# Moving the low-part split of the node features (`XS[:, LO]`) from the Vector engine to GpSimd

A Trainium2 kernel in raw Bass, reviewed for correctness before it was run.

## The reference

~~~python
import numpy as np
import jax
import jax.numpy as jnp
def _softmax(x, axis=-1):
    return jax.nn.softmax(x, axis=axis)
def _gelu(x):
    return jax.nn.gelu(x, approximate=True)
def _silu(x):
    return jax.nn.silu(x)
def _sigmoid(x):
    return jax.nn.sigmoid(x)
def _layernorm(x, axis=-1, eps=1e-05):
    m = jnp.mean(x, axis=axis, keepdims=True)
    v = jnp.var(x, axis=axis, keepdims=True)
    return (x - m) / jnp.sqrt(v + eps)
def _scatter_add(tgt, idx, src, axis=0):
    return tgt.at[idx].add(src)
def _segment_sum(src, seg, n):
    return jax.ops.segment_sum(src, seg, n)
kernel_name = 'mk_gnn_resnorm_d4_gnn_r32_a75adf'
def setup_inputs(seed: int=0):
    np.random.seed(seed)
    _w = jnp.asarray
    def _rec_inputs():
        import jax
        import jax.numpy as jnp
        _gk = jax.random.key(seed)
        x = -6.415e-05 + 1 * jax.random.normal(jax.random.fold_in(_gk, 1), (625, 512), jnp.float32)
        src = jax.random.randint(jax.random.fold_in(_gk, 2), (10000,), 0, 625, jnp.int32)
        dst = jnp.minimum((625 * jax.random.uniform(jax.random.fold_in(_gk, 3), (10000,)) ** 2.0).astype(jnp.int32), 19999)
        _o = jnp.argsort(dst, stable=True)
        src = src[_o]
        dst = dst[_o]
        edge_type_3 = jax.random.randint(jax.random.fold_in(_gk, 13), (10000,), 0, 3, jnp.int32)
        edge_weight1 = -0.00598325 + 0.997157 * jax.random.normal(jax.random.fold_in(_gk, 14), (10000, 1), jnp.float32)
        node_type_3 = jax.random.randint(jax.random.fold_in(_gk, 15), (625,), 0, 3, jnp.int32)
        return (x, src, dst, edge_type_3, edge_weight1, node_type_3)
    x, src, dst, edge_type_3, edge_weight1, node_type_3 = _rec_inputs()
    def _L0_gnn_setup():
        import jax, jax.numpy as jnp
        import numpy as np
        N_NODES = 625
        N_EDGES = 150000
        D_IN = 512
        D_OUT = 512
        N_REL = 3
        N_NT = 3
        key = jax.random.key(seed)
        ks = jax.random.split(key, 8)
        x = jax.random.normal(ks[0], (N_NODES, D_IN), dtype=jnp.float32)
        W_rel = jax.random.normal(ks[1], (N_REL, D_IN, D_OUT), dtype=jnp.float32) * 0.02
        b_rel = jnp.zeros((N_REL, D_OUT), dtype=jnp.float32)
        W_self = jax.random.normal(ks[2], (N_NT, D_IN, D_OUT), dtype=jnp.float32) * 0.02
        b_self = jnp.zeros((N_NT, D_OUT), dtype=jnp.float32)
        edge_src = jax.random.randint(ks[3], (N_EDGES,), 0, N_NODES, dtype=jnp.int32)
        edge_dst = jax.random.randint(ks[4], (N_EDGES,), 0, N_NODES, dtype=jnp.int32)
        edge_type = jax.random.randint(ks[5], (N_EDGES,), 0, N_REL, dtype=jnp.int32)
        node_type = jax.random.randint(ks[6], (N_NODES,), 0, N_NT, dtype=jnp.int32)
        return {'x': x, 'W_rel': W_rel, 'b_rel': b_rel, 'W_self': W_self, 'b_self': b_self, 'edge_src': edge_src, 'edge_dst': edge_dst, 'edge_type': edge_type, 'node_type': node_type}
    _L0_gnn_all = _L0_gnn_setup()
    _L0_gnn_in = {k: v for k, v in _L0_gnn_all.items() if k in ('W_rel', 'b_rel', 'W_self', 'b_self')}
    del _L0_gnn_all
    def _L1_gnn_setup():
        import jax, jax.numpy as jnp
        import numpy as np
        N_NODES = 3125
        N_EDGES = 25600
        D = 512
        L = 3
        LN_EPS = 1e-05
        key = jax.random.key(seed)
        ks = jax.random.split(key, 8)
        x = jax.random.normal(ks[0], (N_NODES, D), dtype=jnp.float32)
        edge_index = jax.random.randint(ks[1], (2, N_EDGES), 0, N_NODES, dtype=jnp.int32)
        scale = 1.0 / np.sqrt(D)
        W_l = jax.random.normal(ks[2], (L, D, D), dtype=jnp.float32) * scale
        W_r = jax.random.normal(ks[3], (L, D, D), dtype=jnp.float32) * scale
        b = jax.random.normal(ks[4], (L, D), dtype=jnp.float32) * 0.01
        ln_g = jnp.ones((L, D), dtype=jnp.float32)
        ln_b = jnp.zeros((L, D), dtype=jnp.float32)
        return {'x': x, 'edge_index': edge_index, 'W_l': W_l, 'W_r': W_r, 'b': b, 'ln_g': ln_g, 'ln_b': ln_b}
    _L1_gnn_all = _L1_gnn_setup()
    _L1_gnn_in = {k: v for k, v in _L1_gnn_all.items() if k in ('W_l', 'W_r', 'b', 'ln_g', 'ln_b')}
    del _L1_gnn_all
    def _L2_gnn_setup():
        import jax, jax.numpy as jnp
        import numpy as np
        N, D, E, L = (625, 512, 5000, 4)
        BN_EPS = 1e-05
        def _gine_layer(x, src, dst, edge_attr, eps, We, be, W1, b1, gamma, beta, W2, b2):
            e = edge_attr @ We + be
            m = jax.nn.relu(x[src] + e)
            agg = jax.ops.segment_sum(m, dst, num_segments=x.shape[0])
            h = ((1.0 + eps) * x + agg) @ W1 + b1
            mu = jnp.mean(h, axis=0)
            var = jnp.mean(jnp.square(h - mu), axis=0)
            h = (h - mu) * jax.lax.rsqrt(var + BN_EPS) * gamma + beta
            h = jax.nn.relu(h)
            return jax.nn.relu(h @ W2 + b2)
        key = jax.random.key(seed)
        ks = jax.random.split(key, 10)
        x = jax.random.normal(ks[0], (N, D), dtype=jnp.float32)
        edge_index = jax.random.randint(ks[1], (2, E), 0, N, dtype=jnp.int64)
        edge_attr = jax.random.normal(ks[2], (E, 1), dtype=jnp.float32)
        s1 = 1.0 / np.sqrt(D)
        params = {'eps': jnp.zeros((L,), jnp.float32), 'We': jax.random.normal(ks[3], (L, 1, D), jnp.float32) * 1.0, 'be': jnp.zeros((L, D), jnp.float32), 'W1': jax.random.normal(ks[4], (L, D, D), jnp.float32) * s1, 'b1': jnp.zeros((L, D), jnp.float32), 'gamma': jnp.ones((L, D), jnp.float32), 'beta': jnp.zeros((L, D), jnp.float32), 'W2': jax.random.normal(ks[5], (L, D, D), jnp.float32) * s1, 'b2': jnp.zeros((L, D), jnp.float32)}
        return {'x': x, 'edge_index': edge_index, 'edge_attr': edge_attr, **params}
    _L2_gnn_all = _L2_gnn_setup()
    _L2_gnn_in = {k: v for k, v in _L2_gnn_all.items() if k in ('eps', 'We', 'be', 'W1', 'b1', 'gamma', 'beta', 'W2', 'b2')}
    del _L2_gnn_all
    def _L3_gnn_setup():
        import jax, jax.numpy as jnp
        import numpy as np
        N_NODES = 10000
        N_EDGES = 5000
        D_IN = 512
        D_OUT = 512
        key = jax.random.key(seed)
        k_x, k_e, k_wl, k_wr = jax.random.split(key, 4)
        x = jax.random.normal(k_x, (N_NODES, D_IN), dtype=jnp.float32)
        edge_index = jax.random.randint(k_e, (2, N_EDGES), 0, N_NODES, dtype=jnp.int64)
        scale = 1.0 / np.sqrt(D_IN)
        W_l = jax.random.normal(k_wl, (D_IN, D_OUT), dtype=jnp.float32) * scale
        W_r = jax.random.normal(k_wr, (D_IN, D_OUT), dtype=jnp.float32) * scale
        b = jnp.zeros((D_OUT,), dtype=jnp.float32)
        return {'x': x, 'edge_index': edge_index, 'W_l': W_l, 'W_r': W_r, 'b': b}
    _L3_gnn_all = _L3_gnn_setup()
    _L3_gnn_in = {k: v for k, v in _L3_gnn_all.items() if k in ('W_l', 'W_r', 'b')}
    del _L3_gnn_all
    return {'x': x, 'src': src, 'dst': dst, 'edge_type_3': edge_type_3, 'edge_weight1': edge_weight1, 'node_type_3': node_type_3, 'L0_gnn_W_rel': _L0_gnn_in['W_rel'], 'L0_gnn_b_rel': _L0_gnn_in['b_rel'], 'L0_gnn_W_self': _L0_gnn_in['W_self'], 'L0_gnn_b_self': _L0_gnn_in['b_self'], 'L1_gnn_W_l': _L1_gnn_in['W_l'], 'L1_gnn_W_r': _L1_gnn_in['W_r'], 'L1_gnn_b': _L1_gnn_in['b'], 'L1_gnn_ln_g': _L1_gnn_in['ln_g'], 'L1_gnn_ln_b': _L1_gnn_in['ln_b'], 'L2_gnn_eps': _L2_gnn_in['eps'], 'L2_gnn_We': _L2_gnn_in['We'], 'L2_gnn_be': _L2_gnn_in['be'], 'L2_gnn_W1': _L2_gnn_in['W1'], 'L2_gnn_b1': _L2_gnn_in['b1'], 'L2_gnn_gamma': _L2_gnn_in['gamma'], 'L2_gnn_beta': _L2_gnn_in['beta'], 'L2_gnn_W2': _L2_gnn_in['W2'], 'L2_gnn_b2': _L2_gnn_in['b2'], 'L3_gnn_W_l': _L3_gnn_in['W_l'], 'L3_gnn_W_r': _L3_gnn_in['W_r'], 'L3_gnn_b': _L3_gnn_in['b']}
def reference(x, src, dst, edge_type_3, edge_weight1, node_type_3, L0_gnn_W_rel, L0_gnn_b_rel, L0_gnn_W_self, L0_gnn_b_self, L1_gnn_W_l, L1_gnn_W_r, L1_gnn_b, L1_gnn_ln_g, L1_gnn_ln_b, L2_gnn_eps, L2_gnn_We, L2_gnn_be, L2_gnn_W1, L2_gnn_b1, L2_gnn_gamma, L2_gnn_beta, L2_gnn_W2, L2_gnn_b2, L3_gnn_W_l, L3_gnn_W_r, L3_gnn_b):
    import jax
    import jax.numpy as jnp
    def _L0_gnn_ref(x, W_rel, b_rel, W_self, b_self, edge_src, edge_dst, edge_type, node_type):
        import jax, jax.numpy as jnp
        import numpy as np
        N_NODES = 625
        N_EDGES = 150000
        D_IN = 512
        D_OUT = 512
        N_REL = 3
        N_NT = 3
        xr = jnp.einsum('nd,rde->rne', x, W_rel)
        msg = xr[edge_type, edge_src] + b_rel[edge_type]
        agg = jax.ops.segment_sum(msg, edge_dst, num_segments=N_NODES)
        xs = jnp.einsum('nd,tde->tne', x, W_self)
        h_self = xs[node_type, jnp.arange(N_NODES)] + b_self[node_type]
        return jax.nn.relu(h_self + agg)
    def _L1_gnn_ref(x, edge_index, W_l, W_r, b, ln_g, ln_b):
        import jax, jax.numpy as jnp
        import numpy as np
        N_NODES = 3125
        N_EDGES = 25600
        D = 512
        L = 3
        LN_EPS = 1e-05
        src = edge_index[0]
        tgt = edge_index[1]
        n = x.shape[0]
        cnt = jax.ops.segment_sum(jnp.ones((src.shape[0],), x.dtype), tgt, num_segments=n)
        inv_cnt = (1.0 / jnp.maximum(cnt, 1.0))[:, None]
        for i in range(W_l.shape[0]):
            x_in = x
            agg = jax.ops.segment_sum(x[src], tgt, num_segments=n) * inv_cnt
            h = agg @ W_l[i].T + x @ W_r[i].T + b[i]
            mu = jnp.mean(h, axis=-1, keepdims=True)
            var = jnp.mean(jnp.square(h - mu), axis=-1, keepdims=True)
            h = (h - mu) * jax.lax.rsqrt(var + LN_EPS) * ln_g[i] + ln_b[i]
            h = jax.nn.relu(h)
            x = h + x_in
        return x
    def _L2_gnn_ref(x, edge_index, edge_attr, eps, We, be, W1, b1, gamma, beta, W2, b2):
        import jax, jax.numpy as jnp
        import numpy as np
        N, D, E, L = (625, 512, 5000, 4)
        BN_EPS = 1e-05
        def _gine_layer(x, src, dst, edge_attr, eps, We, be, W1, b1, gamma, beta, W2, b2):
            e = edge_attr @ We + be
            m = jax.nn.relu(x[src] + e)
            agg = jax.ops.segment_sum(m, dst, num_segments=x.shape[0])
            h = ((1.0 + eps) * x + agg) @ W1 + b1
            mu = jnp.mean(h, axis=0)
            var = jnp.mean(jnp.square(h - mu), axis=0)
            h = (h - mu) * jax.lax.rsqrt(var + BN_EPS) * gamma + beta
            h = jax.nn.relu(h)
            return jax.nn.relu(h @ W2 + b2)
        src, dst = (edge_index[0], edge_index[1])
        for l in range(L):
            x = _gine_layer(x, src, dst, edge_attr, eps[l], We[l], be[l], W1[l], b1[l], gamma[l], beta[l], W2[l], b2[l])
        return x
    def _L3_gnn_ref(x, edge_index, W_l, W_r, b):
        import jax, jax.numpy as jnp
        import numpy as np
        N_NODES = 10000
        N_EDGES = 5000
        D_IN = 512
        D_OUT = 512
        src = edge_index[0]
        dst = edge_index[1]
        n = x.shape[0]
        msg = x[src]
        agg = jax.ops.segment_sum(msg, dst, num_segments=n)
        deg = jax.ops.segment_sum(jnp.ones((src.shape[0],), x.dtype), dst, num_segments=n)
        mean = agg / jnp.maximum(deg, 1.0)[:, None]
        h = mean @ W_l + b + x @ W_r
        return h * jax.nn.sigmoid(h)
    edge_index = jnp.stack([src, dst])
    x = _layernorm(x + _L0_gnn_ref(x, L0_gnn_W_rel, L0_gnn_b_rel, L0_gnn_W_self, L0_gnn_b_self, src, dst, edge_type_3, node_type_3), axis=-1)
    x = _layernorm(x + _L1_gnn_ref(x, edge_index, L1_gnn_W_l, L1_gnn_W_r, L1_gnn_b, L1_gnn_ln_g, L1_gnn_ln_b), axis=-1)
    x = _layernorm(x + _L2_gnn_ref(x, edge_index, edge_weight1, L2_gnn_eps, L2_gnn_We, L2_gnn_be, L2_gnn_W1, L2_gnn_b1, L2_gnn_gamma, L2_gnn_beta, L2_gnn_W2, L2_gnn_b2), axis=-1)
    x = _layernorm(x + _L3_gnn_ref(x, edge_index, L3_gnn_W_l, L3_gnn_W_r, L3_gnn_b), axis=-1)
    return x
_drawn_inputs = setup_inputs
def setup_inputs(seed=0):
    import zlib
    import numpy as np
    out = dict(_drawn_inputs(seed))
    spreads = {'L0_gnn_b_rel': (0.0, 0.1),
     'L0_gnn_b_self': (0.0, 0.1),
     'L1_gnn_ln_g': (1.0, 0.2),
     'L1_gnn_ln_b': (0.0, 0.1),
     'L2_gnn_eps': (0.0, 2.0),
     'L2_gnn_be': (0.0, 0.1),
     'L2_gnn_b1': (0.0, 2.0),
     'L2_gnn_gamma': (1.0, 0.2),
     'L2_gnn_beta': (0.0, 0.1),
     'L2_gnn_b2': (0.0, 0.1),
     'L3_gnn_b': (0.0, 0.1)}
    factors = {'L1_gnn_b': 8.0}
    for name, (base, spread) in spreads.items():
        noise = np.random.default_rng([zlib.crc32(name.encode()), seed]).standard_normal(out[name].shape)
        drawn = base * np.exp(spread * noise) if base else spread * noise
        out[name] = jnp.asarray(drawn.astype(out[name].dtype))
    for name, factor in factors.items():
        out[name] = (out[name] * factor).astype(out[name].dtype)
    return out
~~~

## The kernel before

This version passed the check below.

Parts that the change does not touch are left out, as marked.

~~~python
from contextlib import ExitStack
import numpy as np
import concourse.bass as bass
from concourse import mybir
ALU = mybir.AluOpType
ACT = mybir.ActivationFunctionType
AX_X = mybir.AxisListType.X
F32 = mybir.dt.float32
F16 = mybir.dt.float16
BF16 = mybir.dt.bfloat16
F32R = mybir.dt.float32r
I32 = mybir.dt.int32
P = 128
N = 625
D = 512
E = 10000
NT = -(-N // P)
NP = NT * P
LAST = N - (NT - 1) * P
KT = D // P
HALF = NP // 2
EP = 125
EC = E // EP
RING = 12
GRP = 4
TE = -(-((E - NT) // P + NT) // RING) * RING
PASSES = TE // RING
PACK = 6
BITS = 3
BASE = 1 << BITS
OR = 6
ZR = 4
RECW = 5
HJOBS = ((0, 0), (1, 0), (0, 1), (1, 1), (2, 0), (2, 1), (3, 0), (3, 1))
HBANKS = (0, 1, 2, 3, 4, 7, 5, 6)
HI, LO = 0, 1
THREE = ((HI, HI), (HI, LO), (LO, HI))
LN_EPS = 1e-5
NREL = 3
TRJOBS = NT + 2
NL1 = 3
NL2 = 4
class Chain:
# ... lines 44 to 55 left out
def build(nc, x, src, dst, etype, ew, ntype, weights, b_rel, b_self, b1_l1, ln_g, ln_b,
          eps, we, be, cols, b2, b3, out):
    rec_d = nc.dram_tensor("edge_records", (P * TE, 4), I32).ap()
    xr_d = nc.dram_tensor("rel_rows", (NREL * NP, D), F32).ap()
    xg_d = nc.dram_tensor("gine_rows", (NP, D), F32).ap()
    with ExitStack() as ctx:
        def sb(name, shape, dt=F32):
            return ctx.enter_context(nc.sbuf_tensor(name, shape, dt))
        def sem(name):
            return ctx.enter_context(nc.semaphore(name))
        B = sb("block_in", [P, NT, D])
        X = sb("x_cur", [P, NT, D])
        H = sb("work", [P, NT, D])
        XT = sb("xT", [P, 2, KT, NP], F32R)
        GT = sb("gT", [P, 2, KT, NP], F32R)
        HR = H[:, :, :].rearrange("p t d -> p (t d)").rearrange("p (k n) -> p k n", k=KT)
        AT = sb("adjT", [P, 2, NT, NP], F32R)
        AN = X
        AN_tail = sb("adj_tail", [P, NT, P])
        W = [sb(f"w{i}", [P, 2, KT, D], F32R) for i in range(2)]
        ROW = [sb(f"row{i}", [P, D]) for i in range(6)]
        Z = sb("edge_rows", [P, ZR, D])
        assert ZR == KT
        WS = [sb("w_stage", [P, KT, D]), Z]
        S = [sb(f"onehot_dst{i}", [P, P]) for i in range(ZR)]
        SB = [sb(f"onehot_dst_b{i}", [P, P], BF16) for i in range(OR)]
        OS = [sb(f"onehot_src{i}", [P, NP], BF16) for i in range(OR)]
        RS = sb("records", [P, TE, 4], I32)
# ... lines 84 to 89 left out
        REC = sb("rec_sb", [EP, EC, RECW], I32)
        PAD = RS
# ... lines 92 to 121 left out
        with ExitStack() as ring:
            G = [ring.enter_context(nc.sbuf_tensor(f"gathered{i}", [P, D], F32)) for i in range(RING)]
        XS = sb("x_parts", [P, 2, NT, D], F32R)
        ps = ctx.enter_context(nc.psum_tensor("ps", [P, 8, D], F32))
# ... lines 126 to 143 left out
        w_split = sem("w_split")
        xs_hi = sem("xs_hi")
        xs_made = sem("xs_made")
        row_in = [sem(f"row{i}_in") for i in range(6)]
        dve = sem("dve_chain")
# ... lines 149 to 155 left out
        sp_step = sem("sp_step")
        pool_step = sem("pool_step")
        rec_in = sem("rec_in")
        rec_ok = sem("rec_ok")
# ... lines 160 to 208 left out
        def _(sp):
# ... lines 210 to 248 left out
            for j in (6, 7):
                sp.wait_ge(w_split, j - 1)
                w_load(j)
            with sp.Fori(0, NL1) as l:
                sp.wait_ge(x_made, l * NT + NT)
                sp.sem_inc(sp_step, 1)
                for i, r in ((0, b1_l1), (1, ln_g), (2, ln_b)):
                    sp.dma_start(ROW[i][:, :], r[bass.ds(l, 1), :].broadcast_to([P, D])).then_inc(row_in[i], 16)
                for j in (0, 1):
                    sp.wait_ge(w_split, 2 * l + 7 + j)
                    sp.sem_inc(sp_step, 1)
                    w_load_of(l, 8 + j)
            row_load(3, we[0:1, :])
            row_load(4, be[0:1, :])
            with sp.Fori(0, NL2) as l:
                for n in range(NT):
                    sp.wait_ge(xp_made, l * NT + n + 1)
# ... lines 266 to 268 left out
                sp.wait_ge(we_ok, l + 1)
                sp.sem_inc(sp_step, 1)
                sp.dma_start(ROW[3][:, :], we[bass.ds(l + 1, 1), :].broadcast_to([P, D])).then_inc(row_in[3], 16)
                sp.wait_ge(w_split, 2 * l + 13)
                sp.sem_inc(sp_step, 1)
                w_load_of(l, 14)
                sp.wait_ge(acc_done, l * NT + 2 * NT)
                sp.sem_inc(sp_step, 1)
                w_load_of(l, 15)
            row_load(0, b3)
            for n in range(NT):
                sp.wait_ge(o_made, n + 1)
                rows = P if n < NT - 1 else LAST
                sp.dma_start(out[n * P:n * P + rows, :], H[0:rows, n, :]).then_inc(o_out, 16)
            sp.wait_ge(o_out, 16 * NT)
            sp.wait_ge(row_in[3], 16 * (NL2 + 2))
            sp.wait_ge(row_in[4], 16 * (NL2 + 2))
        @block.gpsimd
        def _(gp):
            gp.memset(tri[:, :], 1.0).then_inc(tri0, 1)
            gp.memset(ident[:, :], 0.0).then_inc(tri0, 1)
            gp.memset(ones[:, :], 1.0).then_inc(consts, 1)
            gp.wait_ge(tri0, 2)
            gp.affine_select(out=tri[:, :], in_=tri[:, :], compare_op=ALU.is_gt, fill=0.0, base=0,
                             pattern=[[1, P]], channel_multiplier=-1).then_inc(consts, 1)
            gp.affine_select(out=ident[:, :], in_=ident[:, :], compare_op=ALU.not_equal, fill=1.0, base=0,
                             pattern=[[-1, P]], channel_multiplier=1).then_inc(consts, 1)
            gp.iota(iota_f[:, :], [[1, P]], base=0, channel_multiplier=0,
                    allow_small_or_imprecise_dtypes=True).then_inc(consts, 1)
            gp.iota(iota_h[:, :], [[1, NP]], base=0, channel_multiplier=0,
                    allow_small_or_imprecise_dtypes=True).then_inc(consts, 1)
            gp.iota(iota_t[:, :], [[1, TE]], base=0, channel_multiplier=0,
                    allow_small_or_imprecise_dtypes=True).then_inc(consts, 1)
            gp.wait_ge(pad_out, 16)
            gp.wait_ge(rec_made, 1)
            for c in range(EC):
                gp.indirect_dma_start(rec_d, bass.IndirectOffsetOnAxis(ap=REC[:, c, 4:5], axis=0),
                                      REC[:, c, 0:4], None).then_inc(scat, 16)
            def gather(table, column, used):
                for t in range(TE):
                    if t % GRP == 0:
                        gp.wait_ge(ring_free, used + t + GRP)
                        gp.sem_inc(pool_step, 1)
                    gp.indirect_dma_start(G[t % RING][:, :], None, table,
                                          bass.IndirectOffsetOnAxis(ap=RS[:, t, column:column + 1], axis=0))\
                        .then_inc(gath[t % RING], 16)
            gp.sem_inc(ring_free, RING)
            gp.wait_ge(rec_in, 16)
            gp.wait_ge(xr_out, 16 * NREL * NT)
            gather(xr_d, 1, 0)
            with gp.Fori(0, NL2) as l:
                gp.wait_ge(xg_out, (l + 1) * (16 * NT))
                gp.sem_inc(pool_step, 1)
                gather(xg_d, 0, l * TE + TE)
        @block.tensor
        def _(pe):
            def transposes(bank, rows, n=None):
                for k in range(KT):
                    mm = pe.transpose(ps[:, bank, k * P:(k + 1) * P], rows[:, k * P:(k + 1) * P], ident[:, :])
                mm.then_inc(tr_done, 1)
            def natural(bank, lt, w, n, first=True, last=True):
                for k in range(KT):
                    for a, b in THREE:
                        mm = pe.matmul(ps[:, bank, :], lt[:, a, k, n * P:(n + 1) * P], w[:, b, k, :],
                                       start=first and k == 0 and (a, b) == THREE[0],
                                       stop=last and k == KT - 1 and (a, b) == THREE[-1])
                return mm
            def zeros(bank, open_):
                return pe.matmul(ps[:, bank, :], zero[:, 0:P], zero[:, :], start=open_, stop=not open_)
            def buckets(i, k):
                word = pe.value_load(packed[0:1, bass.ds(i * (RING // PACK) + k // PACK, 1)],
                                     min_val=0, max_val=BASE ** PACK - 1)
                return [pe.snap((word >> (BITS * m)) & (BASE - 1), min_val=0, max_val=NT - 1) for m in range(PACK)]
            pe.wait_ge(consts, 6)
            pe.wait_ge(tot_made, 1)
            tot = run[:, :, EC - 1]
            pe.matmul(ps[:, 7, 0:NT], tri[:, :], tot, start=True, stop=True)
            pe.matmul(ps[:, 7, NT:2 * NT], ones[:, :], tot, start=True, stop=True).then_inc(pre_made, 1)
            pe.wait_ge(x_in, 16 * NT)
            for n in range(NT):
                transposes(n, B[:, n, :])
            pe.wait_ge(tr_out, NT)
            for q in range(2 * NREL * NT):
                j, n = divmod(q, NT)
                if n == 0:
                    pe.wait_ge(w_split, j + 1)
                if q == 2:
                    pe.wait_ge(pre_read, 1)
                if q >= 8:
                    pe.wait_ge(prod_out, q - 7)
                natural((5 + q) % 8, XT, W[j % 2], n).then_inc(prod_done, 1)
            pe.wait_ge(prod_out, 2 * NREL * NT)
            pe.wait_ge(bucket_made, 1)
            for b in range(7):
                zeros(b, True)
            with pe.Fori(0, PASSES) as i:
                for k in range(RING):
                    if k % PACK == 0:
# ... lines 367 to 377 left out
            for b in range(NT):
                pe.wait_ge(cnt_out, b + 1)
                zeros(b, True)
            with pe.Fori(0, PASSES) as i:
                for k in range(RING):
                    if k % PACK == 0:
# ... lines 384 to 405 left out
            def mean_layer(l, last_x, wcount):
# ... lines 407 to 409 left out
                for a in range(2 * KT):
# ... lines 411 to 415 left out
                    for n in range(NT):
                        if a == 0:
                            pe.wait_ge(xs_made, wcount["xs"] + n + 1)
                        for p, q in THREE:
                            mm = pe.matmul(ps[:, (5, 6, 7, 2, 3, 4, 0, 1)[a], 0:HALF],
                                           XS[:, p, n, f * P:(f + 1) * P],
                                           AT[:, q, n, hf * HALF:(hf + 1) * HALF],
                                           start=n == 0 and (p, q) == THREE[0],
# ... lines 424 to 426 left out
                for n in range(NT):
# ... lines 428 to 436 left out
                    natural((5, 6, 7, 0, 1)[n], GT, W[1], n, first=False).then_inc(prod_done, 1)
            with pe.Fori(0, NL1) as l:
                mean_layer(l, l * NT, {"tr": l * NT + NT, "agg": l * (2 * KT), "w": l * 2 + 6, "xs": l * NT})
            T2 = NT + NL1 * NT
            X2 = NT + NL1 * NT + NT
            with pe.Fori(0, NL2) as l:
                pe.wait_ge(x_made, l * NT + X2)
                for b in range(NT):
                    zeros(b, True)
                with pe.Fori(0, PASSES) as i:
                    for k in range(RING):
                        if k % PACK == 0:
# ... lines 449 to 478 left out
                for k in range(KT):
                    pe.wait_ge(ht_out, l * KT + k + 1)
                    for n in range(NT):
# ... lines 482 to 485 left out
                        if k == KT - 1:
                            mm.then_inc(prod_done, 1)
            mean_layer(NL1, X2 + NL2 * NT,
                       {"tr": T2 + NL2 * NT, "agg": NL1 * 2 * KT, "w": 20, "xs": NT + NL1 * NT})
        @block.scalar
        def _(act):
            def tr_evac(bank, to, n, count):
                act.wait_ge(tr_done, count)
                nc.scalar.copy(to[:, HI, :, n * P:(n + 1) * P],
                               ps[:, bank, :].rearrange("p (k m) -> p k m", k=KT)).then_inc(tr_hi, 1)
            def w_high(j, landed, done):
# ... lines 497 to 499 left out
                for k in range(KT):
                    ins = nc.scalar.copy(W[j % 2][:, HI, k, :], WS[j % 2][:, k, :])
                ins.then_inc(w_hi, 1)
            def x_high(n, count):
                act.wait_ge(x_made, count)
                nc.scalar.copy(XS[:, HI, n, :], X[:, n, :]).then_inc(xs_hi, 1)
            def root(count, n):
                act.wait_ge(ln_var, count)
                nc.scalar.activation(sd[:, n:n + 1], mv[:, n, 1:2], ACT.Sqrt, bias=epst[:, 0:1])\
                    .then_inc(ln_sd, 1)
# ... lines 510 to 525 left out
            def block_end(ln_before, x_before, parts, adj=False):
                for n in range(NT if not adj else TRJOBS):
                    if adj:
                        act.wait_ge(adj_tr, n + 1)
                        to, of = adj_part(HI, n)
                        nc.scalar.copy(to, of).then_inc(adj_hi, 1)
                    if n < NT:
# ... lines 533 to 539 left out
            def mean_layer(tr, agg, landed, done):
# ... lines 541 to 544 left out
                for a in range(2 * KT):
                    f, hf = divmod(a, 2)
                    act.wait_ge(agg_done, agg + a + 1)
                    nc.scalar.copy(GT[:, HI, f, hf * HALF:(hf + 1) * HALF],
                                   ps[:, (5, 6, 7, 2, 3, 4, 0, 1)[a], 0:HALF]).then_inc(agg_hi, 1)
            with act.Fori(0, NL1) as l:
                mean_layer(l * NT + NT, l * (2 * KT), l * 16 + 64, l * NT + 2 * NREL * NT)
                for n in range(NT):
                    root(l * NT + NT + n + 1, n)
                    x_high(n, l * NT + NT + n + 1)
            block_end(NT + NL1 * NT, NT + NL1 * NT, False)
            X2 = NT + NL1 * NT + NT
            T2 = NT + NL1 * NT
            with act.Fori(0, NL2) as l:
                act.wait_ge(row_in[3], l * 16 + 32)
                act.wait_ge(x_made, l * NT + X2)
                nc.scalar.copy(we_psum, ROW[3][:, :]).then_inc(we_ok, 1)
                w_high(0, l * 16 + 112, l * NT + (2 * NREL + NL1) * NT)
                w_high(1, l * 16 + 112, None)
                with act.Fori(0, PASSES) as i:
                    for k in range(RING):
                        act.wait_ge(ring_free, (l * PASSES + i + PASSES + 1) * RING + k + 1)
# ... lines 567 to 573 left out
                def h_high(o):
                    act.wait_ge(ht_norm, l * KT + o + 1)
                    nc.scalar.activation(XT[:, HI, o, :], HR[:, o, :], ACT.Relu).then_inc(ht_hi, 1)
                act.wait_ge(lcol_made, l + 1)
                for a, (o, hf) in enumerate(HJOBS):
# ... lines 579 to 585 left out
                for n in range(NT):
                    act.wait_ge(xp_made, l * NT + NT + n + 1)
                    nc.scalar.activation(X[:, n, :], X[:, n, :], ACT.Relu).then_inc(x_made, 1)
            block_end(NT + NL1 * NT + NT, X2 + NL2 * NT, True)
            mean_layer(T2 + NL2 * NT, NL1 * 2 * KT, 16 * 11, (2 * NREL + NL1 + NL2) * NT)
            for n in range(NT):
                act.wait_ge(sg_in, n + 1)
                nc.scalar.activation(X[:, n, :], H[:, n, :], ACT.Sigmoid).then_inc(sg_out, 1)
            for n in range(NT):
                root(NT + NL1 * NT + NT + NT + n + 1, n)
        @block.vector
        def _(v):
# ... lines 598 to 610 left out
            v.tensor_copy(REC[:, :, 0], e_src[:, :])
            link(v.tensor_copy(REC[:, :, 3].bitcast(F32), e_w[:, :]))
            v.scalar_tensor_tensor(out=REC[:, :, 1], in0=e_typ[:, :], scalar=float(NP), in1=e_src[:, :],
                                   op0=ALU.mult, op1=ALU.add)
            for b in range(NT):
                ins = v.tensor_scalar(oh[:, b, :], bk[:, :], float(b), None, ALU.is_equal)
            link(ins)
            for b in range(NT):
                ins = v.tensor_tensor_scan(run[:, b, :], oh[:, b, :], one80[:, :], 0.0, ALU.add, ALU.add)
            ins.then_inc(tot_made, 1)
            v.wait_ge(pre_made, 1)
            link(v.tensor_scalar(basei[:, :], ps[:, 7, NT:2 * NT], float(P - 1), None, ALU.add))
            link(v.tensor_scalar(basei[:, :], basei[:, :], 7, None, ALU.arith_shift_right))
            link(v.tensor_copy(base[:, 0, :], basei[:, :]))
            link(v.memset(base[:, 3, :], 0.0))
            link(v.tensor_tensor_scan(base[:, 1, :], base[:, 0, :], base[:, 3, :], 0.0, ALU.add, ALU.add))
            link(v.tensor_tensor(base[:, 2, :], base[:, 1, :], base[:, 0, :], ALU.subtract))
            link(v.tensor_scalar(base[:, 2, :], base[:, 2, :], float(P), -1.0, ALU.mult, ALU.add))
            ins = v.tensor_tensor(base[:, 3, :], base[:, 2, :], ps[:, 7, 0:NT], ALU.add)
            link(ins)
            v.sem_inc(pre_read, 1)
            for b in range(NT):
                ins = v.scalar_tensor_tensor(out=run[:, b, :], in0=run[:, b, :], scalar=base[0:EP, 3, b:b + 1],
                                             in1=oh[:, b, :], op0=ALU.add, op1=ALU.mult)
            link(ins)
            link(v.tensor_reduce(slot[:, :], run[:, :, :].rearrange("p b c -> p c b"), AX_X, ALU.add))
            link(v.tensor_copy(ti[:, :], slot[:, :]))
            v.tensor_scalar(ti2[:, :], ti[:, :], P - 1, None, ALU.bitwise_and)
            link(v.tensor_scalar(ti[:, :], ti[:, :], 7, None, ALU.arith_shift_right))
            v.scalar_tensor_tensor(out=REC[:, :, 4], in0=ti2[:, :], scalar=float(TE), in1=ti[:, :],
                                   op0=ALU.mult, op1=ALU.add).then_inc(rec_made, 1)
            def tr_low(bank, to, n, count):
                v.wait_ge(tr_hi, count)
                v.tensor_tensor(to[:, LO, :, n * P:(n + 1) * P], ps[:, bank, :].rearrange("p (k m) -> p k m", k=KT),
                                to[:, HI, :, n * P:(n + 1) * P].bitcast(F32), ALU.subtract).then_inc(tr_out, 1)
            def w_low(j, count):
                v.wait_ge(w_hi, count)
                v.tensor_tensor(W[j % 2][:, LO, :, :], WS[j % 2][:, :, :], W[j % 2][:, HI, :, :].bitcast(F32),
                                ALU.subtract).then_inc(w_split, 1)
            def x_low(n, count):
                v.wait_ge(xs_hi, count)
                v.tensor_tensor(XS[:, LO, n, :], X[:, n, :], XS[:, HI, n, :].bitcast(F32),
                                ALU.subtract).then_inc(xs_made, 1)
            for n in range(NT):
                tr_low(n, XT, n, n + 1)
            w_low(0, 1)
            v.wait_ge(consts, 6)
            link(v.tensor_scalar(tf[:, 0, :], iota_t[:, :], base[0:1, 1, 0:1], None, ALU.is_ge))
            for b in range(1, NT - 1):
                link(v.scalar_tensor_tensor(out=tf[:, b % 2, :], in0=iota_t[:, :], scalar=base[0:1, 1, b:b + 1],
                                            in1=tf[:, 1 - b % 2, :], op0=ALU.is_ge, op1=ALU.add))
            of_tile = tf[:, (NT - 2) % 2, :].rearrange("o (g m) -> o g m", m=PACK)
            word = tf[:, 1 - (NT - 2) % 2, 0:TE // PACK]
            link(v.tensor_copy(word, of_tile[:, :, 0]))
            for m in range(1, PACK):
                link(v.scalar_tensor_tensor(out=word, in0=of_tile[:, :, m], scalar=float(BASE ** m), in1=word,
                                            op0=ALU.mult, op1=ALU.add))
            v.tensor_copy(packed[:, :], word).then_inc(bucket_made, 1)
            v.wait_ge(small_in, 48)
            for t in range(NREL):
                ins = v.tensor_scalar(mask[:, t, :], nti[:, :], float(t), None, ALU.is_equal)
            link(v.tensor_scalar(eps1[:, :], eps1[:, :], 1.0, None, ALU.add))
            for t in range(NREL):
                v.wait_ge(row_in[3 + t], 16)
            for q in range(NREL * NT):
                r, n = divmod(q, NT)
                if n == 0:
                    w_low(r + 1, r + 2)
                v.wait_ge(prod_done, q + 1)
                v.wait_ge(row_in[r], 16)
                to = G[q][:, :] if q < RING else X[:, q - RING, :]
                v.tensor_tensor(to, ps[:, (5 + q) % 8, :], ROW[r][:, :], ALU.add).then_inc(prod_out, 1)
                if r == 0:
                    link(v.tensor_scalar(H[:, n, :], ROW[3][:, :], mask[:, 0, n:n + 1], None, ALU.mult))
                else:
                    link(v.scalar_tensor_tensor(out=H[:, n, :], in0=ROW[3 + r][:, :], scalar=mask[:, r, n:n + 1],
                                                in1=H[:, n, :], op0=ALU.mult, op1=ALU.add))
            for q in range(NREL * NT, 2 * NREL * NT):
                t, n = divmod(q - NREL * NT, NT)
                if n == 0 and t < NREL - 1:
                    w_low(NREL + t + 1, NREL + t + 2)
                v.wait_ge(prod_done, q + 1)
# ... lines 693 to 699 left out
            wt = RS[:, :, 3].bitcast(F32)
            v.sem_inc(oh_used, OR)
            with v.Fori(0, PASSES) as i:
                for k in range(RING):
                    v.wait_ge(oh_used, i * RING + k + 1)
                    v.tensor_scalar(SB[k % OR][:, :], iota_h[:, 0:P], dl[:, bass.ds(i * RING + k, 1)], None,
                                    ALU.is_equal)
                    v.tensor_scalar(OS[k % OR][:, :], iota_h[:, :], srcf[:, bass.ds(i * RING + k, 1)], None,
                                    ALU.is_equal).then_inc(oh_made, 1)
            v.wait_ge(cnt_out, 2 * NT)
            link(v.tensor_tensor(rstd[:, :], deg[:, 0, :], deg[:, 1, :], ALU.add))
            link(v.tensor_scalar(rstd[:, :], rstd[:, :], 1.0, None, ALU.max))
            v.reciprocal(rstd[:, :], rstd[:, :]).then_inc(deg_made, 1)
            def adj_low(a):
                v.wait_ge(adj_hi, a + 1)
                to, of = adj_part(LO, a)
                v.tensor_tensor(to, of, adj_part(HI, a)[0].bitcast(F32), ALU.subtract).then_inc(adj_out, 1)
            v.sem_inc(z_free, ZR)
            with v.Fori(0, PASSES) as i:
                for k in range(RING):
                    v.wait_ge(ring_free, i * RING + k + 1 + RING - ZR)
                    v.tensor_scalar(S[k % ZR][:, :], iota_f[:, :], dl[:, bass.ds(i * RING + k, 1)], None,
                                    ALU.is_equal).then_inc(s_made, 1)
            def stats(rows, n):
                link(v.bn_stats(st[:, n, 0, :], rows))
                v.sem_inc(dve_step, 1)
                v.bn_aggr(mv[:, n, :], st[:, n, 0, :]).then_inc(ln_var, 1)
            def normed(to, rows, n, ln_count):
                v.wait_ge(ln_sd, ln_count)
                link(v.reciprocal(rstd[:, n:n + 1], sd[:, n:n + 1]))
                return v.tensor_scalar(to, rows, mv[:, n, 0:1], rstd[:, n:n + 1], ALU.subtract, ALU.mult)
            for n in range(NT):
                v.wait_ge(acc_done, n + 1)
                link(v.tensor_tensor(H[:, n, :], ps[:, n, :], H[:, n, :], ALU.add))
                link(v.scalar_tensor_tensor(out=H[:, n, :], in0=H[:, n, :], scalar=0.0, in1=B[:, n, :],
                                            op0=ALU.max, op1=ALU.add))
                stats(H[:, n, :], n)
                adj_low(n)
            for n in range(NT):
                v.wait_ge(adj_tr, n + 1)
                normed(X[:, n, :], H[:, n, :], n, n + 1).then_inc(x_made, 1)
                if n < TRJOBS - NT:
                    adj_low(NT + n)
                if n:
                    x_low(n - 1, n)
            x_low(NT - 1, NT)
            def mean_parts(tr, agg, w):
                for n in range(NT):
                    tr_low((2 + n) % 5, XT, n, tr + n + 1)
                w_low(0, w + 1)
                w_low(1, w + 2)
                for a in range(2 * KT):
                    f, hf = divmod(a, 2)
                    v.wait_ge(agg_hi, agg + a + 1)
                    v.tensor_tensor(GT[:, LO, f, hf * HALF:(hf + 1) * HALF],
                                    ps[:, (5, 6, 7, 2, 3, 4, 0, 1)[a], 0:HALF],
                                    GT[:, HI, f, hf * HALF:(hf + 1) * HALF].bitcast(F32),
                                    ALU.subtract).then_inc(agg_out, 1)
            def block_end(ln_before):
                for n in range(NT):
                    link(v.tensor_tensor(H[:, n, :], X[:, n, :], B[:, n, :], ALU.add))
                    stats(H[:, n, :], n)
                for n in range(NT):
                    normed(X[:, n, :], H[:, n, :], n, ln_before + n + 1).then_inc(x_made, 1)
            v.wait_ge(b_made, NT)
            PER1 = 6 * NT
            with v.Fori(0, NL1) as l:
                chain.enter(l * PER1)
                mean_parts(l * NT + NT, l * (2 * KT), l * 2 + 6)
                for n in range(NT):
                    v.wait_ge(prod_done, l * NT + 2 * NREL * NT + n + 1)
                    if n == 0:
                        for i in range(3):
                            v.wait_ge(row_in[i], l * 16 + 32)
                    link(v.tensor_tensor(H[:, n, :], ps[:, (5, 6, 7, 0, 1)[n], :], ROW[0][:, :], ALU.add))
                    stats(H[:, n, :], n)
                    link(normed(H[:, n, :], H[:, n, :], n, l * NT + NT + n + 1))
                    link(v.tensor_tensor(H[:, n, :], H[:, n, :], ROW[1][:, :], ALU.mult))
                    link(v.tensor_tensor(H[:, n, :], H[:, n, :], ROW[2][:, :], ALU.add))
                    ins = v.scalar_tensor_tensor(out=X[:, n, :], in0=H[:, n, :], scalar=0.0, in1=X[:, n, :],
                                                 op0=ALU.max, op1=ALU.add)
                    ins.then_inc(x_made, 1)
                    if n:
                        x_low(n - 1, l * NT + NT + n)
                x_low(NT - 1, l * NT + NT + NT)
                chain.leave(PER1, NL1)
            block_end(NT + NL1 * NT)
            v.wait_ge(row_in[4], 32)
            X2 = NT + NL1 * NT + NT
            T2 = NT + NL1 * NT
            for n in range(NT):
                v.wait_ge(x_made, X2 - NT + n + 1)
                v.tensor_tensor(H[:, n, :], X[:, n, :], ROW[4][:, :], ALU.add).then_inc(xp_made, 1)
            v.wait_ge(b_made, 2 * NT)
            PER2 = 6 * KT + NT
            with v.Fori(0, NL2) as l:
                chain.enter(l * PER2)
                v.tensor_copy(lcol[:, :, :], colt[:, :, bass.ds(l, 1), :].rearrange("p a o k -> p a (o k)"))\
                    .then_inc(lcol_made, 1)
                v.wait_ge(we_ok, l + 1)
                v.sem_inc(dve_step, 1)
                w_low(0, l * 2 + 13)
                w_low(1, l * 2 + 14)
                v.wait_ge(w_split, l * 2 + 14)
                v.sem_inc(dve_step, 1)
                with v.Fori(0, PASSES) as i:
                    for k in range(RING):
                        v.wait_ge(z_free, (l * PASSES + i) * RING + k + 1)
                        v.tensor_scalar(S[k % ZR][:, :], iota_f[:, :], dl[:, bass.ds(i * RING + k, 1)], None,
                                        ALU.is_equal).then_inc(s_made, 1)
                        v.wait_ge(gath[k], (l * PASSES + i + PASSES) * 16 + 16)
                        v.scalar_tensor_tensor(out=Z[:, k % ZR, :], in0=we_psum,
                                               scalar=wt[:, bass.ds(i * RING + k, 1)], in1=G[k][:, :],
                                               op0=ALU.mult, op1=ALU.add).then_inc(ring_free, 1)
                v.wait_ge(x_made, l * NT + X2)
                def g(n):
                    v.wait_ge(acc_done, l * NT + NT + n + 1)
                    v.scalar_tensor_tensor(out=H[:, n, :], in0=X[:, n, :], scalar=eps1[:, bass.ds(l, 1)],
                                           in1=ps[:, n, :], op0=ALU.mult, op1=ALU.add).then_inc(g_made, 1)
                for n in range(NT + 2):
                    if n < NT:
                        g(n)
                    if n >= 2:
                        tr_low(5 + (n - 2) % 3, GT, n - 2, l * NT + T2 + n - 1)
                def h_stats(o, hf):
                    v.wait_ge(ht_raw, l * (2 * KT) + HJOBS.index((o, hf)) + 1)
                    link(v.bn_stats(st[:, o, hf, :], HR[:, o, 0:HALF] if hf == 0 else HR[:, o, HALF:N]))
                def h_norm(o):
                    v.wait_ge(bn_sd, l * KT + o + 1)
                    link(v.reciprocal(rstd[:, o:o + 1], sd[:, o:o + 1]))
                    link(v.tensor_tensor(sc[:, 0, o:o + 1], rstd[:, o:o + 1], lcol[:, 1, o:o + 1], ALU.mult))
                    link(v.tensor_tensor(msc[:, o:o + 1], mv[:, o, 0:1], sc[:, 0, o:o + 1], ALU.mult))
                    link(v.tensor_tensor(sc[:, 1, o:o + 1], lcol[:, 2, o:o + 1], msc[:, o:o + 1], ALU.subtract))
                    v.tensor_scalar(HR[:, o, :], HR[:, o, :], sc[:, 0, o:o + 1], sc[:, 1, o:o + 1], ALU.mult,
                                    ALU.add).then_inc(ht_norm, 1)
                def h_low(o):
                    v.wait_ge(ht_hi, l * KT + o + 1)
                    v.scalar_tensor_tensor(out=XT[:, LO, o, :], in0=HR[:, o, :], scalar=0.0,
                                           in1=XT[:, HI, o, :].bitcast(F32), op0=ALU.max,
                                           op1=ALU.subtract).then_inc(ht_out, 1)
                for o in range(KT):
                    h_stats(o, 0)
                    if o:
                        h_norm(o - 1)
                    h_stats(o, 1)
                    v.sem_inc(dve_step, 1)
                    v.bn_aggr(mv[:, o, :], st[:, o, :, :].rearrange("p a s -> p (a s)")).then_inc(bn_var, 1)
                    if o:
                        h_low(o - 1)
                h_norm(KT - 1)
                h_low(KT - 1)
                v.wait_ge(row_in[5], l * 16 + 32)
                v.wait_ge(row_in[4], l * 16 + 48)
                for n in range(NT):
                    v.wait_ge(prod_done, l * NT + (2 * NREL + NL1) * NT + n + 1)
                    link(v.tensor_tensor(X[:, n, :], ps[:, n, :], ROW[5][:, :], ALU.add))
                    v.scalar_tensor_tensor(out=H[:, n, :], in0=X[:, n, :], scalar=0.0, in1=ROW[4][:, :],
                                           op0=ALU.max, op1=ALU.add).then_inc(xp_made, 1)
                chain.leave(PER2, NL2)
            v.wait_ge(x_made, X2 + NL2 * NT)
            block_end(NT + NL1 * NT + NT)
            for n in range(NT):
                x_low(n, NT + NL1 * NT + n + 1)
            mean_parts(T2 + NL2 * NT, NL1 * 2 * KT, 20)
            v.wait_ge(row_in[0], 16 * (NL1 + 2))
            v.wait_ge(b_made, 3 * NT)
            PR3 = (2 * NREL + NL1 + NL2) * NT
            for n in range(NT):
                v.wait_ge(prod_done, PR3 + n + 1)
                v.tensor_tensor(H[:, n, :], ps[:, (5, 6, 7, 0, 1)[n], :], ROW[0][:, :], ALU.add).then_inc(sg_in, 1)
                v.wait_ge(sg_out, n + 1)
                link(v.tensor_tensor(X[:, n, :], X[:, n, :], H[:, n, :], ALU.mult))
                link(v.tensor_tensor(X[:, n, :], X[:, n, :], B[:, n, :], ALU.add))
                stats(X[:, n, :], n)
            for n in range(NT):
                normed(H[:, n, :], X[:, n, :], n, NT + NL1 * NT + NT + NT + n + 1).then_inc(o_made, 1)
def kernel(**inputs):
    import concourse.bacc as _bacc
    from concourse.bass_utils import run_bass_kernel_spmd as _run
    a = {k: np.asarray(v) for k, v in inputs.items()}
    nodes = np.pad(a["node_type_3"], (0, NP - N)).reshape(NT, P).T
    cols = np.stack([a["L2_gnn_" + c].reshape(NL2, KT, P).transpose(2, 0, 1) for c in ("b1", "gamma", "beta")],
                    axis=1)
    again = lambda r: np.concatenate([r, r[:1]])
    pairs = [(a["L1_gnn_W_r"][i].T, a["L1_gnn_W_l"][i].T) for i in range(NL1)]
    pairs += [(a["L2_gnn_W1"][i], a["L2_gnn_W2"][i]) for i in range(NL2)]
    pairs += [(a["L3_gnn_W_r"], a["L3_gnn_W_l"])]
    weights = np.stack([*a["L0_gnn_W_rel"], *a["L0_gnn_W_self"], *(w for p in pairs for w in p)])
    given = {
        "x": a["x"], "src": a["src"].reshape(EP, EC), "dst": a["dst"].reshape(EP, EC),
        "etype": a["edge_type_3"].reshape(EP, EC), "ew": a["edge_weight1"].reshape(EP, EC), "ntype": nodes,
        "weights": weights, "b_rel": a["L0_gnn_b_rel"], "b_self": a["L0_gnn_b_self"],
        "b1_l1": a["L1_gnn_b"], "ln_g": a["L1_gnn_ln_g"], "ln_b": a["L1_gnn_ln_b"],
        "eps": a["L2_gnn_eps"].reshape(1, NL2), "we": again(a["L2_gnn_We"].reshape(NL2, D)),
        "be": again(a["L2_gnn_be"]), "cols": cols,
        "b2": a["L2_gnn_b2"], "b3": a["L3_gnn_b"].reshape(1, D),
    }
    nc = _bacc.Bacc("TRN2", target_bir_lowering=False, num_devices=1)
    arrays, args = {}, []
    for name, v in given.items():
        arrays[f"in_{name}"] = np.ascontiguousarray(v)
        args.append(nc.dram_tensor(f"in_{name}", v.shape, mybir.dt.from_np(v.dtype), kind="ExternalInput").ap())
    args.append(nc.dram_tensor("out_0", (N, D), F32, kind="ExternalOutput").ap())
# ... lines 903 to 905 left out
~~~

## The change

The change takes the subtraction that forms the low half of each split feature row, `X - HI`, off the busy Vector queue and gives it to GpSimd, which is otherwise idle between the edge gathers. A helper `x_lows` waits for ScalarE's high half, subtracts, and raises `xs_made`. It runs once after block 0, once per layer of block 1 and once before block 3. Two waits on `xs_made` replace the ordering that Vector's own later waits and signals used to give before `X` is rewritten and before the gather ring reuses the same bytes.

~~~diff
--- before.py
+++ after.py
@@ -315,12 +315,23 @@
             gp.sem_inc(ring_free, RING)
             gp.wait_ge(rec_in, 16)
             gp.wait_ge(xr_out, 16 * NREL * NT)
             gather(xr_d, 1, 0)
+            def x_lows(count):
+                for n in range(NT):
+                    gp.wait_ge(xs_hi, count + n + 1)
+                    gp.sem_inc(pool_step, 1)
+                    gp.tensor_tensor(XS[:, LO, n, :], X[:, n, :], XS[:, HI, n, :].bitcast(F32),
+                                     ALU.subtract).then_inc(xs_made, 1)
+            x_lows(0)
+            with gp.Fori(0, NL1) as l:
+                x_lows(l * NT + NT)
+            gp.wait_ge(xs_made, NT + NL1 * NT)
             with gp.Fori(0, NL2) as l:
                 gp.wait_ge(xg_out, (l + 1) * (16 * NT))
                 gp.sem_inc(pool_step, 1)
                 gather(xg_d, 0, l * TE + TE)
+            x_lows(NT + NL1 * NT)
         @block.tensor
         def _(pe):
             def transposes(bank, rows, n=None):
                 for k in range(KT):
@@ -646,12 +657,8 @@
             def w_low(j, count):
                 v.wait_ge(w_hi, count)
                 v.tensor_tensor(W[j % 2][:, LO, :, :], WS[j % 2][:, :, :], W[j % 2][:, HI, :, :].bitcast(F32),
                                 ALU.subtract).then_inc(w_split, 1)
-            def x_low(n, count):
-                v.wait_ge(xs_hi, count)
-                v.tensor_tensor(XS[:, LO, n, :], X[:, n, :], XS[:, HI, n, :].bitcast(F32),
-                                ALU.subtract).then_inc(xs_made, 1)
             for n in range(NT):
                 tr_low(n, XT, n, n + 1)
             w_low(0, 1)
             v.wait_ge(consts, 6)
@@ -739,11 +746,8 @@
                 v.wait_ge(adj_tr, n + 1)
                 normed(X[:, n, :], H[:, n, :], n, n + 1).then_inc(x_made, 1)
                 if n < TRJOBS - NT:
                     adj_low(NT + n)
-                if n:
-                    x_low(n - 1, n)
-            x_low(NT - 1, NT)
             def mean_parts(tr, agg, w):
                 for n in range(NT):
                     tr_low((2 + n) % 5, XT, n, tr + n + 1)
                 w_low(0, w + 1)
@@ -778,12 +782,10 @@
                     link(v.tensor_tensor(H[:, n, :], H[:, n, :], ROW[2][:, :], ALU.add))
                     ins = v.scalar_tensor_tensor(out=X[:, n, :], in0=H[:, n, :], scalar=0.0, in1=X[:, n, :],
                                                  op0=ALU.max, op1=ALU.add)
                     ins.then_inc(x_made, 1)
-                    if n:
-                        x_low(n - 1, l * NT + NT + n)
-                x_low(NT - 1, l * NT + NT + NT)
                 chain.leave(PER1, NL1)
+            v.wait_ge(xs_made, NT + NL1 * NT)
             block_end(NT + NL1 * NT)
             v.wait_ge(row_in[4], 32)
             X2 = NT + NL1 * NT + NT
             T2 = NT + NL1 * NT
@@ -857,10 +859,8 @@
                                            op0=ALU.max, op1=ALU.add).then_inc(xp_made, 1)
                 chain.leave(PER2, NL2)
             v.wait_ge(x_made, X2 + NL2 * NT)
             block_end(NT + NL1 * NT + NT)
-            for n in range(NT):
-                x_low(n, NT + NL1 * NT + n + 1)
             mean_parts(T2 + NL2 * NT, NL1 * 2 * KT, 20)
             v.wait_ge(row_in[0], 16 * (NL1 + 2))
             v.wait_ge(b_made, 3 * NT)
             PR3 = (2 * NREL + NL1 + NL2) * NT
~~~

## The check

The check is the build for the chip, then a run in the instruction-level simulator with its race detector on. The run must end, and the outputs must be finite and agree with the reference within bounds. The ways it can end:

A. it passes
B. a data race: two accesses to the same memory (SBUF, PSUM or DRAM) that nothing orders, a PSUM bank conflict among them
C. a semaphore race: a wait that different increments can meet, or an increment or clear that is not ordered with a wait and can change what the wait sees
D. deadlock or hang: instructions wait on each other for ever, whether the build finds the cycle, the simulator stops, or the run times out
E. NaN or inf turns up in an output or on the way
F. wrong values: finite, but they differ from the reference by more than the check allows
G. a read of memory that was never written or still holds another tile's data, or an access out of bounds
H. the build refuses the kernel: no space, an operand or instruction that the hardware rules do not allow, or a check of the builder such as low-precision accumulation
I. the chip stops the program with an error

## The review, before the run

**`XS` over the gather ring (most dangerous).** The `ring` ExitStack closes before `XS` is allocated. `XS` (2·5·2 KiB = 20 KiB per partition) therefore appears to lie on `G[0..9]`, with the LO half on `G[5..9]`.
- Block 0: GpSimd writes LO only after `xs_hi`. Behind that stand ScalarE's `x_high`, `x_made`, Vector's `acc_done` wait, and PE having consumed every gathered row.
- Before the block 2 gathers, `gp.wait_ge(xs_made, NT + NL1 * NT)` waits for GpSimd's own 20th subtraction. PE's last reads of `XS` precede `prod_done`, `x_made` and `xs_hi`, so they are also behind it.
- Block 3: the last Vector reads of `G` feed `Z`, PE, `acc_done`, the layer tail and `x_made`. ScalarE and then GpSimd follow.

**Counts.** `x_high` runs 5 + 15 + 5 = 25 times; the post-block-1 `block_end` passes `False`.
- `x_lows(0)` waits for 1..5, the loop `l * NT + NT` for 6..20, and the final call for 21..25.
- `xs_made` reaches 25. PE waits for 1..15 in the three layers and 21..25 in the last `mean_layer`. Values 16..20 have no PE reader, which is why explicit waits are needed there.
- All `xs_made` increments now come from one engine in order, so a count names one subtraction.

**`X` rewritten under the GpSimd read.** In layer l, Vector writes `X[:, n, :]` after `prod_done`. PE raises it only after the a == 0 pass waited for all five `xs_made`, so the previous layer's reads are finished.
- After the third layer no PE wait covers the reads; `v.wait_ge(xs_made, NT + NL1 * NT)` stands before `block_end` writes `X`.
- In block 3 ScalarE's Sigmoid writes `X` after `sg_in`, which follows `prod_done`.

**Ordering that Vector's old `xs_hi` waits supplied.** The update of `X` carries `x_made` but no `link`, and the old wait also proved its completion to Vector.
- The next trip's accesses to `H`, `mv` and `X` follow `prod_done`, hence `xs_made`, `xs_hi` and `x_made`.
- The exit from block 1 is covered by the new wait, including `block_end` reading `X` and overwriting `H`.
- After the normalisation before block 3, the accesses to `H` and `X` again follow `prod_done`.

**Ordering that PE took from Vector's `xs_made` (least trusted).** In block 0, `x_low(0)` used to follow `adj_low(6)` on Vector. `xs_made` ≥ 1 therefore also implied that the adjacency low parts and their PSUM reads were finished. Now, of Vector's work, it implies only what runs up to `normed` for row 0.
- PE's code here is partly hidden. `mean_layer` transposes all five rows of `X`, and `mean_parts` expects those transposes first. They need `x_made` = 5.
- The fifth `normed` comes after `adj_low(6)` on Vector. The kernel already relies on in-order completion, linking only the last instruction of a run.
- Thus `AT` and bank 5 remain ordered even without an explicit `adj_out` wait.
- In later layers, bank 5, 6 and 7 reads are linked before the matching `x_made`. PE takes all five during a == 0 before using banks 6 and 7.

**Deadlock.** GpSimd reaches `x_lows(0)` after issuing its 84 block 0 gathers. The last group waits for `ring_free` = 84, which is 12 seeded plus 72 consumed. Block 1 needs nothing else from GpSimd, and block 2's `xg_out` comes after the Vector wait, whose 20 increments need no block 2 gather. The last gather wait is 420 of 432. No cycle.

**Same-engine GpSimd hazards.** Successive LO writes to one row are separated by PE and `xs_hi`, and those of values 16..20 from the block 3 writes by GpSimd's own wait for 20. The five rows are disjoint. The operation is elementwise, so each Q7 core stays on its own partitions.

**Operands and numerics.** All operands are [128, 512] in SBUF. The Trainium skill, PSUM — Partial Sum Buffer, bars GpSimd from PSUM, and none is used. The subtraction and dtypes match the old Vector call; a float32r output on GpSimd is the remaining build doubt. The residual is small and short, so rounding there matters little.

**Leftovers.** No visible `x_low` call remains. `x_low` never used `link`, so `PER1` stays 30. `pool_step` is only a step counter.

Chances: A 86%, B 6%, C 1%, D 2%, E 0.5%, F 1%, G 0.5%, H 2.5%, I 0.5%.
Forecast: A

## The result

The version passed the check.

## An earlier try

An earlier version of this change failed with a data race:

~~~text
RaceCondition: Single-core race (core 0)
WRITE(x_cur) without proper synchronization with prior op READ(x_cur) which is Pool instruction #193, but this WRITE is only synchronized with Pool instructions through #192.
Prior Instruction I-823 :  PL TensorTensor out=[dt.float32r@x_parts_set+2560:[[5120, 128], [1, 512]]] in=[dt.float32@x_cur_set:[[2560, 128], [1, 512]], dt.float32@x_parts_set:[[5120, 128], [1, 512]]] op=AluOpType.subtract  update:S[xs_made]++1
Current Instruction I-4720 : DVE TensorScalarPtr wait:S[dve_chain]>=167 out=[dt.float32@x_cur_set:[[2560, 128], [1, 512]]] in=[dt.float32@work_set:[[2560, 128], [1, 512]], dt.float32@mv_set:[[10, 128], [1, 1]], dt.float32@rstd_set:[[5, 128], [1, 1]]] op0=AluOpType.subtract reverse0=False op1=AluOpType.mult reverse1=False apply_transpose=False is_tensor_scalar_addr=False is_scalar_tensor_tensor=False is_tensor_tensor_scan=False negate_second_output=False  update:S[x_made]++1
~~~

From that version to this one:

~~~diff
--- before.py
+++ after.py
@@ -778,18 +778,19 @@
                     link(v.tensor_tensor(H[:, n, :], ps[:, (5, 6, 7, 0, 1)[n], :], ROW[0][:, :], ALU.add))
                     stats(H[:, n, :], n)
                     link(normed(H[:, n, :], H[:, n, :], n, l * NT + NT + n + 1))
                     link(v.tensor_tensor(H[:, n, :], H[:, n, :], ROW[1][:, :], ALU.mult))
                     link(v.tensor_tensor(H[:, n, :], H[:, n, :], ROW[2][:, :], ALU.add))
                     ins = v.scalar_tensor_tensor(out=X[:, n, :], in0=H[:, n, :], scalar=0.0, in1=X[:, n, :],
                                                  op0=ALU.max, op1=ALU.add)
                     ins.then_inc(x_made, 1)
                 chain.leave(PER1, NL1)
+            v.wait_ge(xs_made, NT + NL1 * NT)
             block_end(NT + NL1 * NT)
             v.wait_ge(row_in[4], 32)
             X2 = NT + NL1 * NT + NT
             T2 = NT + NL1 * NT
             for n in range(NT):
                 v.wait_ge(x_made, X2 - NT + n + 1)
                 v.tensor_tensor(H[:, n, :], X[:, n, :], ROW[4][:, :], ALU.add).then_inc(xp_made, 1)
             v.wait_ge(b_made, 2 * NT)
             PER2 = 6 * KT + NT
~~~

## Which parts matter

Each of these was run through the same check:

- the change without its part at lines 650 to 653 (from `def x_low(n, count):`) of the kernel before: passed the check

## Why

The version passed. One hazard is decided by a run, and the rest is reading.

**`X` rewritten after block 1.** Before the change, `x_low` and `block_end` both ran on Vector, and the `link` waits in `block_end`, on Vector instructions later than `x_low`, kept the low-part read of `X` ahead of the next write. On GpSimd that order is gone.

Inside the layers PE restores it. In its a == 0 pass PE waits for `wcount["xs"] + n + 1` for all five rows, and only later raises `prod_done`. Vector waits for that before it writes `X[:, n, :]`.

The third layer breaks the pattern. Its trip of `x_lows(l * NT + NT)` has l = 2 and raises `xs_made` from 15 to 20. The three PE trips wait only for 1..5, 6..10 and 11..15, and the last `mean_layer` starts at 21. No PE wait sits between the third trip's reads and `block_end`.

The line that closes this is `v.wait_ge(xs_made, NT + NL1 * NT)`, a wait for 20. The earlier try differs only by lacking it, and it failed with a data race on `x_cur`. The reported read is a GpSimd subtraction whose output starts at `x_parts` element 2560. That is LO · NT · D, so it is row 0 of the low half. The reported write is a Vector subtract-then-multiply that raises `x_made`, the form of `normed`. It carried only a `dve_chain` wait. Its earlier `ln_sd` wait ties Vector to ScalarE, but nothing tied it to the GpSimd read. Adding the one line turned the failure into a pass.

**`XS` against the gather ring.** `XS` is allocated after the `ring` stack closes, so by the printed order it appears to take bytes of `G`. Before block 2 gathers into them, GpSimd has `gp.wait_ge(xs_made, NT + NL1 * NT)`. This line was already in the earlier try. In this version `xg_out` appears to come after Vector's new wait, through `xp_made`, so the GpSimd wait may now be redundant. A version without it was not run.

For block 3, `x_lows(NT + NL1 * NT)` waits for `xs_hi` 21..25. Those values follow `x_made`, and that follows the last reads of `G`.

**Counts.** There are 5 + 15 + 5 subtractions, each raising `xs_made` once on one engine in order. A smaller base in `x_lows` would let GpSimd subtract before ScalarE's high half existed. A larger one would stall it. Neither was run.

**Block 3's `X`.** The Sigmoid writes `X` after `sg_in`, which follows `prod_done` and so PE's waits for 21..25.

**No cycle.** The Vector wait for 20 needs GpSimd's first 20 subtractions, which come after the block 0 gathers and wait for `xs_hi`; no block 2 gather feeds them. GpSimd's block 2 gathers come after its own 20 subtractions in its program.

**What the evidence does not settle.** The run that kept the old `x_low` definition passed, but it kept a function that nothing calls, so it says nothing about ordering. The indirect ordering that PE once took from Vector's `xs_made`, with the adjacency low parts ahead of it, is gone in this version, and the run still passed. Part of that PE code is left out, so which edge carries it cannot be quoted.

## On a chip

A simulator pass does not show that the move saves time: the Trainium skill, GPSIMD Engine Reference, measures a two-input elementwise add at about half of Vector's speed and says GpSimd shares its SBUF interfaces with Vector instructions that have two SBUF inputs. The same page warns that consecutive GpSimd instructions do not synchronise the eight cores; by the code each subtraction reads and writes the same partitions, so that hazard does not arise between the subtractions. No run on a chip is shown.

## The review in hindsight

The forecast was right, and the step that decided it was the count: "Values 16..20 have no PE reader, which is why explicit waits are needed there." It then tied this to the exact place: "After the third layer no PE wait covers the reads; `v.wait_ge(xs_made, NT + NL1 * NT)` stands before `block_end` writes `X`." The earlier try, which lacked that line, raced at just this write, so the review had found the load-bearing line.

It was also right that the counts reach 25 and that no cycle exists. Its remaining build doubt, a float32r output on GpSimd, did not come true: the build accepted it.

Its least trusted place was elsewhere: the ordering PE used to take from Vector's `xs_made` in block 0. The pass is consistent with its argument there, though part of the PE code is left out and no run isolates it.

One small gap is that it treated the two waits for 20 as separate guards. It did not ask whether GpSimd's own wait is already implied through `xp_made` and `xg_out` once Vector waits.

## What to carry to other kernels

When an operation moves to another engine, list every later write to its inputs and every reuse of its output that the old engine's own later waits and signals protected, and find a wait for each. Check the last trip of each loop separately: a consumer that orders the earlier trips may not exist after the last one, as with `xs_made` values 16..20 here. A wait on a third engine's signal covers a read by the engine that received the work only where that signal is itself ordered after the read, as `prod_done` from PE is inside the layers here and `ln_sd` from ScalarE was not.
